# A change to a kernel

A Trainium2 kernel in raw Bass. Each change is traced through the code before it is run; then its result is given, and at the end why.

## The inputs

The reference program's inputs, by name, type and shape:

~~~text
x: float32 [4, 512, 64, 64]
L0_conv_norm_g: float32 [512]
L0_conv_norm_b: float32 [512]
L0_conv_in_proj_w: float32 [512, 128]
L0_conv_conv_w: float32 [256, 4]
L0_conv_conv_b: float32 [256]
L0_conv_x_proj_w: float32 [40, 256]
L0_conv_dt_proj_w: float32 [256, 8]
L0_conv_dt_proj_b: float32 [256]
L0_conv_A_log: float32 [256, 16]
L0_conv_D_param: float32 [256]
L0_conv_out_proj_w: float32 [128, 256]
L0_conv_proj_w: float32 [512, 512]
L0_conv_proj_b: float32 [512]
L0_conv_skip_scale: float32 [1]
L1_attn_Wq: float32 [512, 512]
L1_attn_bq: float32 [512]
L1_attn_Wk: float32 [512, 512]
L1_attn_bk: float32 [512]
L1_attn_Wv: float32 [512, 512]
L1_attn_bv: float32 [512]
L1_attn_Wo: float32 [512, 512]
L1_attn_bo: float32 [512]
L1_attn_temperature: float32 [1]
L1_ffn_weight: float32 [512, 512]
L1_ffn_bias: float32 [512]
~~~

## The kernel

This version passes the check below. Parts that the changes do not touch are left out, as marked.

~~~python
from contextlib import ExitStack
import numpy as np
import concourse.bass as bass
from concourse import mybir
F32 = mybir.dt.float32
BF16 = mybir.dt.bfloat16
ALU = mybir.AluOpType
ACT = mybir.ActivationFunctionType
P = 128
T = 512
KT = 4
NS = 16
NM = 2
# ... lines 14 to 16 left out
HR = 4
# ... lines 18 to 20 left out
def need(eng, sem, value):
    if isinstance(value, int) and value <= 0:
        return
    eng.wait_ge(sem, value)
def setup_stage(nc, io, k):
# ... lines 26 to 29 left out
    with ExitStack() as ctx:
        def sb(name, shape, dt=F32):
            return ctx.enter_context(nc.sbuf_tensor(name, shape, dt))
# ... lines 33 to 62 left out
        def _(sp):
            cols = lambda a: a.rearrange("(k p) -> p k", p=P)
            xp, n = io["x_proj_w"], 0
            NR = xp.shape[0] - 2 * NS
            loads = [
# ... lines 68 to 73 left out
                (k["b"][:, :], cols(io["norm_b"])), (k["pb"][:, :], cols(io["proj_b"])),
                (k["A"][:, :, :], io["A_log"].rearrange("(m p) s -> p m s", p=P)),
                (k["skip"][:, :], io["skip_scale"].rearrange("(a n) -> a n", a=1).broadcast_to([P, 1])),
# ... lines 77 to 80 left out
            for at in (0, 64, 96):
                sp.dma_start(raw_xp[at:at + 2 * NS, :], xp[NR:NR + 2 * NS, :]).then_inc(w_ld, 16)
# ... lines 83 to 93 left out
        def _(pool):
# ... lines 95 to 97 left out
            nc.gpsimd.memset(k["sel"][:, :, :], 0.0).then_inc(small, 1)
# ... lines 99 to 119 left out
            for n, (at, s0, one) in enumerate([(at, s0, one) for at in (0, 64, 96) for s0, one in ((0, 0.5), (NS, 1.0))]):
                pool.wait_ge(small, 5 + n)
                part = k["sel"][:, s0:s0 + NS, :]
                nc.gpsimd.affine_select(out=part, in_=part, compare_op=ALU.not_equal, fill=one, base=-at - s0,
                                        pattern=[[-1, NS], [0, P]], channel_multiplier=1).then_inc(small, 1)
# ... lines 125 to 136 left out
        def _(act):
            for n, (_, dst) in enumerate(turns):
                act.wait_ge(tr_ready, n + 1)
                scale = 0.5 if KT <= n < KT + NM else 1.0
                nc.scalar.activation(dst, tr[n % 2][:, :], ACT.Copy, scale=scale).then_inc(tr_copied, 1)
            act.wait_ge(w_ld, 16 * 17)
            act.wait_ge(consts, 8)
            nc.scalar.activation(k["A"][:, :, :], k["A"][:, :, :], ACT.Exp).then_inc(gn_act, 1)
            act.wait_ge(gn_act, 1)
            nc.scalar.activation(k["A"][:, :, :], k["A"][:, :, :], ACT.Copy, scale=-1.0).then_inc(gn_act, 1)
            nc.scalar.activation(k["cbh"][:, :], k["cb"][:, :], ACT.Copy, scale=0.5).then_inc(gn_act, 1)
            nc.scalar.activation(k["D"][:, :], k["D"][:, :], ACT.Copy, scale=0.5).then_inc(gn_act, 1)
# ... lines 149 to 151 left out
            nc.scalar.activation(k["gsc"][:, :], gv[:, :], ACT.Exp, scale=-0.5).then_inc(gn_act, 1)
        @block.vector
        def _(dve):
            dve.wait_ge(w_ld, 16 * 17)
            dve.wait_ge(consts, 8)
            for m in range(NM):
                for t in range(TAPS):
                    nc.vector.tensor_scalar(k["cdiag"][:, m, t, :], k["ident"][:, :], cw[:, m, t:t + 1],
                                            None, ALU.mult)
# ... lines 161 to 172 left out
            nc.vector.tensor_tensor(gv[:, :], ms[:, 0, :], ms[:, 0, :], ALU.mult).then_inc(ms_ready, 1)
# ... lines 174 to 178 left out
            nc.vector.tensor_tensor(gv[:, :], gm[:, 0, :], gm[:, 0, :], ALU.mult).then_inc(gn_step, 1)
# ... lines 180 to 182 left out
            nc.vector.scalar_tensor_tensor(out=k["gbi"][:, :], in0=gm[:, 0, :], scalar=-1.0,
                                           in1=k["gsc"][:, :], op0=ALU.mult, op1=ALU.mult)
def mamba_stage(nc, io, k, x1):
    x = io["x"]
    NBATCH, C, L = x.shape
    NT = L // T
    PAIRS = NBATCH // 2
    BODIES = NT * PAIRS
    CH = 2 * KT
    with ExitStack() as ctx:
        def sb(name, shape, dt=F32):
            return ctx.enter_context(nc.sbuf_tensor(name, shape, dt))
        def pb(name):
            return ctx.enter_context(nc.psum_tensor(name, [P, T], F32))
        def sem(name):
            return ctx.enter_context(nc.semaphore(name))
        xb = [sb(f"xb{j}", [P, KT, T]) for j in range(2)]
        xn = [sb(f"xn{j}", [P, KT, T]) for j in range(2)]
        sq = sb("sq", [P, KT, T])
        rs = sb("rs", [P, T])
# ... lines 203 to 209 stand in the diff
        rest = sb("rest", [P, T])
        parts = [sb(f"parts{j}", [P, T], BF16) for j in range(2)]
        ex = sb("ex", [P, NM, T])
        lnp = sb("lnp", [P, NM, T])
        lost = sb("lost", [P, T])
        rel = sb("rel", [P, NM, T])
        dt = [sb(f"dt{j}", [P, NM, T]) for j in range(2)]
        u = [sb(f"u{j}", [P, NM, T]) for j in range(2)]
        dbx = [sb(f"dbx{j}", [P, NM, T]) for j in range(2)]
# ... lines 219 to 228 stand in the diff
        P_ready, P_free, Q_ready, Q_free = sem("P_ready"), sem("P_free"), sem("Q_ready"), sem("Q_free")
        xg_ready, sq1_ready, rs1_ready, nm1_ready, xn_ready = (
            sem(s) for s in ("xg_ready", "sq1_ready", "rs1_ready", "nm1_ready", "xn_ready"))
        sq2_ready, rs2_ready, nm2_ready, yn_ready = (
            sem(s) for s in ("sq2_ready", "rs2_ready", "nm2_ready", "yn_ready"))
        ln_step = sem("ln_step")
        halo_in, halo_saved = sem("halo_in"), sem("halo_saved")
        xc_ready, zs_ready = sem("xc_ready"), sem("zs_ready")
        part_copied, rest_ready, parts_ready = sem("part_copied"), sem("rest_ready"), sem("parts_ready")
        abs_ready, ex_ready, ln_ready, lost_step, dt_ready, u_ready = (
            sem(s) for s in ("abs_ready", "ex_ready", "ln_ready", "lost_step", "dt_ready", "u_ready"))
        B_ready, C_ready, dbx_ready, cs_ready, dA_ready = (
            sem(s) for s in ("B_ready", "C_ready", "dbx_ready", "cs_ready", "dA_ready"))
        scan_done, st_saved, hc_ready, hc_used = (
            sem(s) for s in ("scan_done", "st_saved", "hc_ready", "hc_used"))
        y_used, yg_ready = sem("y_used"), sem("yg_ready")
        def prep_no(g, I, c, n):
            final = isinstance(I, int) and I == 2 * BODIES - 1
            return PREP * g + LN * (I + 1 + (c == KT - 1 and not final)) + n
        def ln1_no(I, n):
            return n if isinstance(I, int) and I == 0 else (PREP * KT + LN) * I - PREP + n
# ... lines 250 to 258 left out
        def bodies(eng, body):
            body(0, True, False)
            with eng.Fori(1, BODIES - 1) as i:
                body(i, False, False)
            body(BODIES - 1, False, True)
        def steps(i, first, last):
            for ch in range(CH):
                for s in range(NS):
                    yield (ch, s, CH * i + ch, 2 * i + ch // KT,
                           not (first and ch == 0), not (last and ch == CH - 1))
        @block.sync
        def _(sp):
# ... lines 271 to 280 left out
            with sp.Fori(0, BODIES - 1) as i:
# ... lines 282 to 284 left out
            for j in range(2):
                store(BODIES - 1, j)
        @block.tensor
        def _(pe):
            mm = nc.tensor.matmul
            def group(ready, free, n, bank, pairs):
                need(pe, free, n)
                last = len(pairs) - 1
                for a, (w, v) in enumerate(pairs):
                    ins = mm(bank[:, :], w, v, start=(a == 0), stop=(a == last))
# ... lines 295 to 297 left out
            def ln1(I, j, n):
                need(pe, *((xg_ready, KT * (I + 1)) if n == 0 else (sq1_ready, I + 1)))
                mean_of(P_ready, P_free, ln1_no(I, n), bP, xn[j] if n == 0 else sq)
            def prep(g, I, ch, n):
                c, j, q = ch % KT, ch // KT % 2, ch % 2
                no = prep_no(g, I, c, n)
                if n < 2:
                    if n == 0:
                        need(pe, xn_ready, KT * (I + 1))
                    group(P_ready, P_free, no, bP, [(k["w_in"][:, n * P:(n + 1) * P], xn[j][:, c, :])])
                elif n < 4:
                    m = n - 2
                    need(pe, P_free, prep_no(g, I, c, m) + 1)
                    need(pe, halo_in, g + 1)
                    group(P_ready, P_free, no, bP,
                          [(k["cdiag"][:, m, t, :], xi[:, m, t:t + T]) for t in range(TAPS)])
                elif n == 4:
                    need(pe, xc_ready, NM * (g + 1))
                    group(P_ready, P_free, no, bP, [(k["w_xp"][:, m, :], xc[q][:, m, :]) for m in range(NM)])
                else:
                    need(pe, P_free, prep_no(g, I, c, 4) + 1)
                    group(P_ready, P_free, no, bP, [(k["w_dt"][:, n - 5, :], dbc[:, :])])
            def gate(g, I, ch, m):
# ... lines 321 to 330 stand in the diff
                need(pe, hc_ready, NS * g + s + 1)
                for m in range(NM):
                    ins = mm(yp[m][:, :], k["ident"][:, :], hc[s % 2][:, m, :], start=(s == 0), stop=(s == NS - 1))
                ins.then_inc(hc_used, 1)
            def out(g, I):
                need(pe, yg_ready, g + 1)
# ... lines 337 to 350 left out
            def tail(s, g, I, c):
                if s == 1:
                    out(g, I)
                if c == KT - 1 and s in POST_PE:
                    post(I, POST_PE.index(s))
            def body(i, first, last):
                for ch, s, g, I, before, after in steps(i, first, last):
                    if s < NS - 2:
                        spread(NS * g + s + 2, s + 2, ch % 2)
                    elif after:
                        if s == NS - 2:
                            pe.wait_ge(parts_ready, g + 2)
                        spread(NS * g + s + 2, s + 2 - NS, (ch + 1) % 2)
                    if s >= 2:
                        total(g, s - 2)
                    if before:
                        tail(s, g - 1, 2 * i + (ch - 1) // KT, (ch - 1) % KT)
                    if after and s in PREP_PE:
                        prep(g + 1, 2 * i + (ch + 1) // KT, ch + 1, PREP_PE.index(s))
# ... lines 370 to 373 left out
                    if s == NS - 1:
                        total(g, NS - 2)
                        total(g, NS - 1)
            for n in range(LN):
                ln1(0, 0, n)
            for n in range(PREP):
                prep(0, 0, 0, n)
# ... lines 381 to 384 left out
            for s in range(NS):
                tail(s, CH * BODIES - 1, 2 * BODIES - 1, KT - 1)
        @block.scalar
        def _(act):
            A = nc.scalar.activation
            def ln1_scale(i, j, I, c):
                if c == 0:
                    act.wait_ge(x_ld[j], 16 * (i + 1))
                    if not (isinstance(I, int) and I < 2):
                        need(act, Q_free, out_no(KT * (I - 1) - 1, I - 2) + 1)
                at = bass.ds(i % PAIRS * (2 * KT) + j * KT + c, 1)
                A(xn[j][:, c, :], xb[j][:, c, :], ACT.Identity, scale=k["gsc"][:, at],
                  bias=k["gbi"][:, at]).then_inc(xg_ready, 1)
            def ln1_square(I, j):
                act.wait_ge(P_free, ln1_no(I, 0) + 1)
                if not (isinstance(I, int) and I < 2):
                    need(act, Q_ready, post_no(I - 2, 1) + 1)
                A(sq[:, :, :], xn[j][:, :, :], ACT.Square).then_inc(sq1_ready, 1)
            def rstd(ready, free, n, bank, done):
                act.wait_ge(ready, n + 1)
                A(rs[:, :], bank[:, :], ACT.Ln, bias=k["eps"][:, :]).then_inc(free, 1)
                act.wait_ge(free, n + 1)
                A(rs[:, :], rs[:, :], ACT.Exp, scale=-0.5).then_inc(done, 1)
            def affine(v, src, n, c, done):
                act.wait_ge(src, n)
                A(v[:, c, :], v[:, c, :], ACT.Identity, scale=k["g"][:, c:c + 1],
                  bias=k["b"][:, c:c + 1]).then_inc(done, 1)
            def prep(g, I, ch, n):
                no = prep_no(g, I, ch % KT, n)
                q = ch % 2
                act.wait_ge(P_ready, no + 1)
                if n < 2:
                    if n == 0:
                        need(act, halo_saved, g)
                    A(xi[:, n, HALO:], bP[:, :], ACT.Copy).then_inc(P_free, 1)
# ... lines 420 to 425 stand in the diff
                    A(th[:, m, :], bP[:, :], ACT.Tanh, scale=0.5, bias=k["cbh"][:, m:m + 1]).then_inc(P_free, 1)
                elif n == 4:
                    need(act, rest_ready, g)
                    A(dbc[:, :], bP[:, :], ACT.Copy).then_inc(P_free, 1)
# ... lines 430 to 441 stand in the diff
            def softplus(g):
                act.wait_ge(ex_ready, NM * (g + 1))
                need(act, dt_ready, g)
                A(lnp[:, :, :], ex[:, :, :], ACT.Ln, bias=1.0).then_inc(ln_ready, 1)
# ... lines 446 to 457 stand in the diff
                        act.wait_ge(Q_free, post_no(I, 0) + 1)
                        need(act, P_ready, ln1_no(I, 1) + 1)
                        A(sq[:, :, :], y2[:, :, :], ACT.Square).then_inc(sq2_ready, 1)
                    if s == 5:
                        rstd(Q_ready, Q_free, post_no(I, 1), bQ, rs2_ready)
                    if s in (8, 9):
                        for a in range(2):
                            affine(y2, nm2_ready, I + 1, 2 * (s - 8) + a, yn_ready)
            def body(i, first, last):
                for ch, s, g, I, before, after in steps(i, first, last):
                    n = NS * g + s
                    decay(n, s, ch % 2, 0, g)
                    decay(n, s, ch % 2, 1, g)
                    if s < NS - 1 or after:
                        c_copy(n + 1, (s + 1) % HR)
                    if before:
                        tail(s, g - 1, 2 * i + (ch - 1) // KT, (ch - 1) % KT)
                    if after and s in PREP_ACT:
                        prep(g + 1, 2 * i + (ch + 1) // KT, ch + 1, PREP_ACT.index(s))
                    if after and s == 11:
                        softplus(g + 1)
                    if s in Z_ACT:
                        gate(g, I, Z_ACT.index(s))
                    more = not (last and ch >= KT)
                    j = (ch // KT + 1) % 2
                    if ch % KT == 1 and more:
                        if s in (5, 6, 7, 9):
                            ln1_scale(i + (ch // KT), j, I + 1, (5, 6, 7, 9).index(s))
                        if s == 13:
                            ln1_square(I + 1, j)
                        if s == 14:
                            rstd(P_ready, P_free, ln1_no(I + 1, 1), bP, rs1_ready)
                    if ch % KT == 2 and s in (2, 5, 6, 9) and more:
                        affine(xn[j], nm1_ready, I + 2, (2, 5, 6, 9).index(s), xn_ready)
            for c in range(KT):
                ln1_scale(0, 0, 0, c)
            ln1_square(0, 0)
            rstd(P_ready, P_free, ln1_no(0, 1), bP, rs1_ready)
            for c in range(KT):
                affine(xn[0], nm1_ready, 1, c, xn_ready)
            for n in range(PREP):
                prep(0, 0, 0, n)
            softplus(0)
            c_copy(0, 0)
            bodies(act, body)
            for s in range(NS):
                tail(s, CH * BODIES - 1, 2 * BODIES - 1, KT - 1)
        @block.vector
        def _(dve):
            tt = nc.vector.tensor_tensor
            stt = nc.vector.scalar_tensor_tensor
            def centre(ready, free, n, bank, v):
                dve.wait_ge(ready, n + 1)
                tt(v[:, :, :], v[:, :, :], bank[:, :].unsqueeze(1).broadcast_to([P, KT, T]), ALU.subtract)\
                    .then_inc(free, 1)
            def prep(g, I, ch, n):
                no = prep_no(g, I, ch % KT, n)
                q = ch % 2
                if n in (2, 3):
                    m = n - 2
                    dve.wait_ge(P_free, no + 1)
                    stt(out=xc[q][:, m, :], in0=th[:, m, :], scalar=1.0, in1=xc[q][:, m, :],
                        op0=ALU.add, op1=ALU.mult).then_inc(xc_ready, 1)
                elif n >= 5:
                    m = n - 5
                    step = 2 * (NM * g + m)
                    dve.wait_ge(ex_ready, NM * g + m + 1)
                    nc.vector.tensor_scalar(lost[:, :], ex[:, m, :], 1.0, -1.0, ALU.add, ALU.add)\
                        .then_inc(lost_step, 1)
                    dve.wait_ge(lost_step, step + 1)
                    tt(lost[:, :], ex[:, m, :], lost[:, :], ALU.subtract).then_inc(lost_step, 1)
                    need(dve, dt_ready, g)
                    dve.wait_ge(lost_step, step + 2)
                    stt(out=rel[:, m, :], in0=bP[:, :], scalar=k["dtb"][:, m:m + 1], in1=lost[:, :],
                        op0=ALU.add, op1=ALU.max).then_inc(P_free, 1)
            def gate(g, I, m):
                dve.wait_ge(Q_free, z_no(g, I, m) + 1)
                stt(out=zs[:, m, :], in0=tz[:, m, :], scalar=1.0, in1=zs[:, m, :],
                    op0=ALU.add, op1=ALU.mult).then_inc(zs_ready, 1)
            def split_rest(g, q):
                dve.wait_ge(part_copied, 2 * g + 1)
                need(dve, parts_ready, g)
                stt(out=rest[:, :], in0=parts[q][:, :], scalar=k["later"][:, :], in1=dbc[:, :],
                    op0=ALU.mult, op1=ALU.add).then_inc(rest_ready, 1)
            def split_last(g, q):
                dve.wait_ge(part_copied, 2 * g + 2)
                tt(parts[q][96:P, :], rest[96:P, :], parts[q][96:P, :], ALU.subtract).then_inc(parts_ready, 1)
            def drive(n, s, q, g):
                if s == 0:
# ... lines 547 to 553 stand in the diff
                need(dve, st_saved, n - HR + 1)
# ... lines 555 to 561 stand in the diff
                if s == 0:
                    gate(g, I, 1)
                if s == 1:
                    dve.wait_ge(hc_used, NS * (g + 1))
                    for m in range(NM):
                        stt(out=yt[:, m, :], in0=xc[q][:, m, :], scalar=k["D"][:, m:m + 1], in1=yp[m][:, :],
                            op0=ALU.mult, op1=ALU.add).then_inc(y_used, 1)
                    dve.wait_ge(y_used, NM * (g + 1))
                    dve.wait_ge(zs_ready, NM * (g + 1))
                    if not (isinstance(g, int) and g == 0):
                        need(dve, Q_ready, out_no(g - 1, I if c else I - 1) + 1)
                    stt(out=yg[:, :, :], in0=yt[:, :, :], scalar=0.5, in1=zs[:, :, :],
                        op0=ALU.mult, op1=ALU.mult).then_inc(yg_ready, 1)
                if s == 2:
                    dve.wait_ge(Q_ready, out_no(g, I) + 1)
                    stt(out=y2[:, c, :], in0=xn[j][:, c, :], scalar=k["skip"][:, :], in1=bQ[:, :],
                        op0=ALU.mult, op1=ALU.add).then_inc(Q_free, 1)
                if c == KT - 1:
                    if s == 3:
                        dve.wait_ge(Q_free, post_no(I, 0))
                        centre(Q_ready, Q_free, post_no(I, 0), bQ, y2)
                    if s in (10, 11, 12, 13):
                        o = s - 10
                        no = post_no(I, LN + o)
                        dve.wait_ge(Q_ready, no + 1)
                        stt(out=xb[j][:, o, :], in0=bQ[:, :], scalar=k["pb"][:, o:o + 1], in1=xb[j][:, o, :],
                            op0=ALU.add, op1=ALU.add).then_inc(Q_free, 1)
            def body(i, first, last):
                for ch, s, g, I, before, after in steps(i, first, last):
                    n = NS * g + s
                    if s < NS - 1:
                        drive(n + 1, s + 1, ch % 2, g)
                    elif after:
                        drive(n + 1, 0, (ch + 1) % 2, g + 1)
                    scans(n, s, i % PAIRS * CH + ch)
                    if before:
                        tail(s, g - 1, 2 * i + (ch - 1) // KT, (ch - 1) % CH)
                    if after and s in PREP_DVE[2:]:
                        prep(g + 1, 2 * i + (ch + 1) // KT, ch + 1, PREP_DVE.index(s))
                    if after and s == 8:
                        split_rest(g + 1, (ch + 1) % 2)
                    if after and s == 10:
                        split_last(g + 1, (ch + 1) % 2)
                    if s == NS - 1:
                        gate(g, I, 0)
                    if ch % KT == 1 and s == 12 and not (last and ch >= KT):
                        centre(P_ready, P_free, ln1_no(I + 1, 0), bP, xn[(ch // KT + 1) % 2])
            centre(P_ready, P_free, ln1_no(0, 0), bP, xn[0])
            for n in range(PREP):
                prep(0, 0, 0, n)
            split_rest(0, 0)
            split_last(0, 0)
            drive(0, 0, 0, 0)
            bodies(dve, body)
            for s in range(NS):
                tail(s, CH * BODIES - 1, 2 * BODIES - 1, CH - 1)
        @block.gpsimd
        def _(pool):
            tt = nc.gpsimd.tensor_tensor
            def scaled(v, rsem, I, done):
                pool.wait_ge(rsem, I + 1)
                tt(v[:, :, :], v[:, :, :], rs[:, :].unsqueeze(1).broadcast_to([P, KT, T]), ALU.mult)\
                    .then_inc(done, 1)
            def halo(at):
                return k["halo"][:, bass.ds(at, 1), :, :].rearrange("p a m t -> p (a m) t")
            def prep_waits(s, g, I, c):
                if s == 1:
                    if not (isinstance(g, int) and g == 0):
                        pool.wait_ge(P_ready, prep_no(g - 1, I if c else I - 1, (c - 1) % KT, 3) + 1)
                        pool.wait_ge(halo_saved, g)
                if s == 4:
                    pool.wait_ge(P_free, prep_no(g, I, c, 1) + 1)
                    pool.wait_ge(halo_in, g + 1)
                if s == 8:
                    pool.wait_ge(P_free, prep_no(g, I, c, 4) + 1)
                    need(pool, cs_ready, NS * (g - 1))
                if s == 9:
                    pool.wait_ge(rest_ready, g + 1)
            def prep(s, g, c, at):
                p = parts[c % 2]
                if s == 1:
                    nc.gpsimd.tensor_copy(xi[:, :, 0:HALO], halo(at)).then_inc(halo_in, 1)
                if s == 4:
                    nc.gpsimd.tensor_copy(halo(at), xi[:, :, T:T + HALO]).then_inc(halo_saved, 1)
                if s == 8:
                    nc.gpsimd.tensor_copy(p[:, :], dbc[:, :]).then_inc(part_copied, 1)
                if s == 9:
                    nc.gpsimd.tensor_copy(p[:, :], rest[:, :]).then_inc(part_copied, 1)
            def step_size(g, I, c, q):
                pool.wait_ge(ln_ready, g + 1)
                pool.wait_ge(P_free, prep_no(g, I, c, 6) + 1)
                need(pool, dA_ready, NM * NS * (g - 1))
                tt(dt[q][:, :, :], lnp[:, :, :], rel[:, :, :], ALU.add).then_inc(dt_ready, 1)
                pool.wait_ge(dt_ready, g + 1)
                need(pool, dbx_ready, NS * (g - 1))
                tt(u[q][:, :, :], dt[q][:, :, :], xc[q][:, :, :], ALU.mult).then_inc(u_ready, 1)
            def weigh(n, s, at):
                pool.wait_ge(cs_ready, n + 1)
                need(pool, hc_used, n - 1)
                pool.wait_ge(scan_done, NM * (n + 1))
                tt(hc[s % 2][:, :, :], h[s % HR][:, :, :], cs[s % HR][:, :].unsqueeze(1).broadcast_to([P, NM, T]),
                   ALU.mult).then_inc(hc_ready, 1)
                kept = k["state"][:, bass.ds(at, 1), :].rearrange("p a (m s) -> p (a m) s", m=NM)
                nc.gpsimd.tensor_copy(kept[:, :, s:s + 1], h[s % HR][:, :, T - 1:T]).then_inc(st_saved, 1)
            def body(i, first, last):
                for ch, s, g, I, before, after in steps(i, first, last):
                    at = i % PAIRS * CH + ch
                    nxt = at + 1 if ch < CH - 1 else (i + 1) % PAIRS * CH
                    I1 = 2 * i + (ch + 1) // KT
                    if after:
                        prep_waits(s, g + 1, I1, (ch + 1) % KT)
                    weigh(NS * g + s, s, at)
                    if after:
                        prep(s, g + 1, (ch + 1) % KT, nxt)
                    if s == 6 and ch % KT == 0 and before:
                        scaled(y2, rs2_ready, I - 1, nm2_ready)
                    if after and s == 12:
                        step_size(g + 1, I1, (ch + 1) % KT, (ch + 1) % 2)
                    if ch % KT == 1 and s == 15 and not (last and ch >= KT):
                        scaled(xn[(ch // KT + 1) % 2], rs1_ready, I + 1, nm1_ready)
            scaled(xn[0], rs1_ready, 0, nm1_ready)
            for s in (1, 4, 8, 9):
                prep_waits(s, 0, 0, 0)
                prep(s, 0, 0, 0)
            step_size(0, 0, 0, 0)
            bodies(pool, body)
            scaled(y2, rs2_ready, 2 * BODIES - 1, nm2_ready)
NU_COLS = 128
HEADS = 8
PAIR = 16
QKV = 12
OF = 8
ROUND = 1.5 * 2 ** 23
# ... lines 695 to 721 left out
def attention_stage(nc, io, x1, out):
# ... lines 723 to 725 left out
    with ExitStack() as ctx:
        def sb(name, shape, dt=F32):
            return ctx.enter_context(nc.sbuf_tensor(name, shape, dt))
        def pb(name):
            return ctx.enter_context(nc.psum_tensor(name, [P, T], F32))
# ... lines 731 to 758 left out
        bl = pb("a_bl")
        pr = [pb("a_pr0"), pb("a_pr1")]
        bc, bg = pb("a_bc"), pb("a_bg")
        wb = [pb("a_wb0"), pb("a_wb1")]
# ... lines 763 to 776 left out
        def lnA_no(U, n):
            return n if isinstance(U, int) and U == 0 else 4 * U - LN + n
        def lnB_no(i, n):
            return 4 * i + (LN if isinstance(i, int) and i == NU - 1 else 2 * LN) + n
        def qkv_no(U, a):
            return a // 2 + (0 if isinstance(U, int) and U == 0 else 10 * U - OF // 2)
        def of_no(i, a):
            return 10 * i + (QKV // 2 if isinstance(i, int) and i == NU - 1 else QKV) + a // 2
# ... lines 785 to 792 left out
        def _(sp):
# ... lines 794 to 802 left out
            loads = [
# ... lines 804 to 813 left out
                (rtemp[:, :], io["attn_temperature"].rearrange("(a n) -> a n", a=1).broadcast_to([P, 1])),
# ... lines 815 to 819 left out
            def body(i, j, more):
                if more and not (isinstance(i, int) and i == NU - 2):
# ... lines 822 to 831 left out
        def _(pe):
            mm = nc.tensor.matmul
            def accumulate(bank, pairs):
                last = len(pairs) - 1
                for a, (wt, mv) in enumerate(pairs):
                    ins = mm(bank, wt, mv, start=(a == 0), stop=(a == last))
# ... lines 838 to 878 left out
            def feature_sums(U):
# ... lines 880 to 883 left out
                for at, src in ((0, q), (32, kx)):
                    for n in range(NB):
                        for c in range(KT):
                            row = at + n * HEADS + 2 * c
                            pairs.append((put[:, P - row:2 * P - row], src[:, c, n * W:(n + 1) * W]))
                accumulate(bg[:, W:2 * W], pairs)
            def dots(U, c):
                pe.wait_ge(prd_ready, KT * U + c + 1)
                for a in range(PAIR):
                    row = a * HEADS + 2 * c
                    ins = mm(bg[:, 0:W], put[:, P - row:2 * P - row], prd[c % 2][:, a, :],
# ... lines 895 to 917 left out
            def spread_w(i, c):
                if c == 0:
                    pe.wait_ge(w_ready, i + 1)
                for n in range(NB):
                    no = PAIR * i + NB * c + n
                    need(pe, wb_free, no - 1 if c or n else no)
                    for s in range(NB):
                        ins = mm(wb[n % 2][:, s * W:(s + 1) * W], spread[:, c, n * NB + s, :], w[:, :],
# ... lines 926 to 964 left out
            mm(bc[:, 0:2], M["mean"], fsum[:, :], start=True, stop=True).then_inc(fw_pe, 1)
# ... lines 966 to 975 left out
        def _(act):
            A = nc.scalar.activation
            def squareA(U):
                act.wait_ge(l_free, lnA_no(U, 0) + 1)
                if not (isinstance(U, int) and U == 0):
                    act.wait_ge(l_ready, lnA_no(U, 0))
                A(sq[:, :, :], qn[:, :, :], ACT.Square).then_inc(sqa, 1)
            def rstd(no, done, used, count):
                act.wait_ge(l_ready, no + 1)
                need(act, used, count)
                A(rs[:, :], bl[:, :], ACT.Ln, bias=eps[:, :]).then_inc(l_free, 1)
                act.wait_ge(l_free, no + 1)
                A(rs[:, :], rs[:, :], ACT.Exp, scale=-0.5).then_inc(done, 1)
            def qkv(U, a):
                b, o = a % 2, a % KT
                act.wait_ge(pr_ready[b], qkv_no(U, a) + 1)
                if a < 2 * KT:
                    if o == 0:
                        need(act, g_free, U)
                    A((q if a < KT else kx)[:, o, :], pr[b][:, :], ACT.Tanh, scale=0.5,
                      bias=(bqh if a < KT else bkh)[:, o:o + 1]).then_inc(pr_free[b], 1)
                else:
                    need(act, wb_free, PAIR * (U - 1) + NB * (o + 1))
                    A(v[:, o, :], pr[b][:, :], ACT.Identity, bias=bias["bv"][:, o:o + 1]).then_inc(pr_free[b], 1)
            def take_dots(U):
                act.wait_ge(prd_used, KT * (U + 1))
                need(act, w_ready, U)
                A(gs[:, :, :].rearrange("p a t -> p (a t)"), bg[:, 0:2 * W], ACT.Copy).then_inc(g_free, 1)
            def body(i, j, more):
# ... lines 1005 to 1009 left out
                A(al[:, :], csk[:, :], ACT.Tanh, scale=0.5).then_inc(al_ready, 1)
# ... lines 1011 to 1013 left out
                A(e[:, :], mx[:, :], ACT.Exp).then_inc(e_ready, 1)
# ... lines 1015 to 1018 left out
                A(sq[:, :, :], xf[:, :, :], ACT.Square).then_inc(sqb, 1)
# ... lines 1020 to 1022 left out
                for o in range(KT):
# ... lines 1024 to 1026 left out
                    A(y[:, o, :], pr[b][:, :], ACT.Identity, bias=bias["bf"][:, o:o + 1]).then_inc(pr_free[b], 1)
            act.wait_ge(w_ld, 16 * 15)
            A(bqh[:, :], bias["bq"][:, :], ACT.Copy, scale=0.5).then_inc(fw_act, 1)
            A(bkh[:, :], bias["bk"][:, :], ACT.Copy, scale=0.5).then_inc(fw_act, 1)
            act.wait_ge(fw, 5)
            A(y[:, :, :], wf[:, :, :], ACT.Sign, bias=fneg[:, :]).then_inc(fw_act, 1)
# ... lines 1033 to 1040 left out
        def _(dve):
            tt, ts, stt = nc.vector.tensor_tensor, nc.vector.tensor_scalar, nc.vector.scalar_tensor_tensor
            def centre(no, dst, src):
                dve.wait_ge(l_ready, no + 1)
                tt(dst[:, :, :], src[:, :, :], bl[:, :].unsqueeze(1).broadcast_to([P, KT, T]), ALU.subtract)\
                    .then_inc(l_free, 1)
            def centreA(U, j):
                if not (isinstance(U, int) and U == 0):
# ... lines 1049 to 1052 left out
            def sigmoid(U, a0, dst, done):
                for b in range(2):
                    dve.wait_ge(pr_free[b], qkv_no(U, a0 + 2 + b) + 1)
                ts(dst[:, :, :], dst[:, :, :], 0.5, 0.5, ALU.mult, ALU.add).then_inc(done, 1)
            def products(U, c):
# ... lines 1058 to 1060 left out
                for n in range(NB):
                    ins = tt(prd[c % 2][:, n * NB:(n + 1) * NB, :],
                             q[:, c, n * W:(n + 1) * W].unsqueeze(1).broadcast_to([P, NB, W]),
                             kx[:, c, :].rearrange("p (s t) -> p s t", s=NB), ALU.mult)
                ins.then_inc(prd_ready, 1)
            def chain(i, n):
                dve.wait_ge(c_ready, KT * i + n + 1)
                step = 7 * i
                if n == 0:
# ... lines 1070 to 1074 left out
                    tt(tk[:, :, :].rearrange("p a t -> p (a t)"), rec[:, :, :].rearrange("p a t -> p (a t)"),
                       bc[:, 2 * W:4 * W], ALU.mult).then_inc(c_free, 1)
                elif n == 1:
# ... lines 1078 to 1081 left out
                    ts(z[:, :], z[:, :], 1.0, rtemp[:, 0:1], ALU.min, ALU.mult).then_inc(csk_ready, 1)
                elif n == 2:
                    need(dve, e_ready, i)
                    dve.wait_ge(csk_ready, 2 * i + 2)
                    tt(mx[:, :], z[:, :], bc[:, 0:W], ALU.max).then_inc(c_step, 1)
                    dve.wait_ge(c_step, step + 3)
                    tt(mx[:, :], mx[:, :], bc[:, W:2 * W], ALU.max).then_inc(c_step, 1)
                    dve.wait_ge(c_step, step + 4)
                    tt(mx[:, :], mx[:, :], bc[:, 2 * W:3 * W], ALU.max).then_inc(c_free, 1)
                    dve.wait_ge(c_free, KT * i + 3)
                    tt(mx[:, :], z[:, :], mx[:, :], ALU.subtract).then_inc(zz_ready, 1)
                    dve.wait_ge(al_ready, i + 1)
                    stt(out=w1[:, :], in0=al[:, :], scalar=1.0, in1=rec[:, 1, :], op0=ALU.add, op1=ALU.mult)\
                        .then_inc(c_step, 1)
                else:
                    dve.wait_ge(e_ready, i + 1)
                    stt(out=w2[:, :], in0=gs[:, 0, :], scalar=0.5 * C, in1=e[:, :], op0=ALU.mult, op1=ALU.mult)\
# ... lines 1099 to 1101 left out
                    tt(w2[:, :], w1[:, :], w2[:, :], ALU.mult).then_inc(c_step, 1)
                    dve.wait_ge(c_step, step + 7)
                    dve.wait_ge(c_free, KT * i + 4)
                    if not (isinstance(i, int) and i == 0):
                        dve.wait_ge(wb_ready, PAIR * i)
                    tt(w[:, :], w2[:, :], rsum[:, :], ALU.mult).then_inc(w_ready, 1)
            def weigh(i, c):
                for n in range(NB):
# ... lines 1110 to 1115 left out
                    tt(prod[n % 2][:, :, :].rearrange("p s t -> p (s t)"), wb[n % 2][:, :], v[:, c, :], ALU.mult)\
# ... lines 1117 to 1125 left out
            def quantise(i):
# ... lines 1127 to 1131 left out
                ts(qd[:, :, :], qd[:, :, :], 7.0, ROUND, ALU.mult, ALU.add).then_inc(y_step, 1)
                dve.wait_ge(y_step, 2 * i + 2)
                ts(qd[:, :, :], qd[:, :, :], ROUND, 1.0 / 7.0, ALU.subtract, ALU.mult).then_inc(qd_ready, 1)
            def body(i, j, more):
# ... lines 1136 to 1151 left out
                if not (isinstance(i, int) and i == 0):
# ... lines 1153 to 1166 left out
            ts(fmean[:, :], bc[:, 0:2], 1.0 / C, None, ALU.mult).then_inc(fw, 1)
            dve.wait_ge(fw, 4)
            ts(fneg[:, :], fmean[:, 0:1], -1.0, None, ALU.mult).then_inc(fw, 1)
            nc.vector.reciprocal(rtemp[:, :], rtemp[:, :]).then_inc(fw, 1)
            dve.wait_ge(fw_act, 3)
            tt(y[:, :, :], y[:, :, :], wf[:, :, :], ALU.subtract).then_inc(fw, 1)
            dve.wait_ge(fw, 7)
            tt(y[:, :, :], wf[:, :, :], y[:, :, :], ALU.add).then_inc(fw, 1)
            dve.wait_ge(fw, 8)
            ts(wf[:, :, :], y[:, :, :], fmean[:, 1:2], None, ALU.mult).then_inc(fw, 1)
# ... lines 1177 to 1184 left out
        def _(pool):
            tt = nc.gpsimd.tensor_tensor
            def scaled(v_, rsem, n, done):
                pool.wait_ge(rsem, n)
                tt(v_[:, :, :], v_[:, :, :], rs[:, :].unsqueeze(1).broadcast_to([P, KT, T]), ALU.mult)\
                    .then_inc(done, 1)
            def prepareA(U, j):
                scaled(qn, rsa, U + 1, qn_ready)
                pool.wait_ge(qn_ready, U + 1)
                tt(X[j][:, :, :], X[j][:, :, :], qn[:, :, :], ALU.add).then_inc(r1_ready, 1)
            def add_up(i, c):
                for n in range(NB):
# ... lines 1197 to 1200 left out
                    tt(half[:, :, :], pr_[:, 0:2, :], pr_[:, 2:4, :], ALU.add).then_inc(half_ready, 1)
                    pool.wait_ge(half_ready, no + 1)
                    tt(up[:, c, n, :], half[:, 0, :], half[:, 1, :], ALU.add).then_inc(up_ready, 1)
            def finish(i):
                pool.wait_ge(qd_ready, i + 1)
                for o in range(KT):
                    tt(qd[:, o, :], qd[:, o, :], y[:, o, :], ALU.subtract).then_inc(ste_step, 1)
                pool.wait_ge(ste_step, 2 * KT * i + KT)
                for o in range(KT):
                    tt(qd[:, o, :], y[:, o, :], qd[:, o, :], ALU.add).then_inc(ste_step, 1)
                pool.wait_ge(ste_step, 2 * KT * (i + 1))
                for o in range(KT):
                    tt(qd[:, o, :], t2[:, o, :], qd[:, o, :], ALU.add).then_inc(res_ready, 1)
            def body(i, j, more):
                if more:
                    prepareA(i + 1, 1 - j)
                if not (isinstance(i, int) and i == 0):
# ... lines 1218 to 1225 left out
def constants(nc, ctx, NBATCH, C):
    def sb(name, shape, dt=F32):
        return ctx.enter_context(nc.sbuf_tensor(name, shape, dt))
    NX = NBATCH * KT
    return {
        "w_in": sb("w_in", [P, KT * P]), "w_xp": sb("w_xp", [P, NM, P]), "w_dt": sb("w_dt", [P, NM, P]),
        "w_out": sb("w_out", [P, NM, P]), "w_proj": sb("w_proj", [P, KT, C]),
        "cdiag": sb("cdiag", [P, NM, TAPS, P]), "sel": sb("sel", [P, 2 * NS, P], BF16),
# ... lines 1234 to 1236 left out
        "g": sb("g", [P, KT]), "b": sb("b", [P, KT]), "pb": sb("pb", [P, KT]), "skip": sb("skip", [P, 1]),
        "A": sb("A", [P, NM, NS]), "gsc": sb("gsc", [P, NX]), "gbi": sb("gbi", [P, NX]),
# ... lines 1239 to 1275 left out
~~~

## The check

Each version is built for the chip and then run in the instruction-level simulator with its race detector on. The run must end, and the outputs must be finite and agree with the reference within bounds. A version can fail by a data race, a semaphore race, a deadlock, NaN or inf, wrong values, a read of memory that it has not written, or a refusal by the build. The simulator fills memory that was never written with NaN and refuses most reads of bytes that still belong to an earlier tile.

## Change 1, to the kernel above

~~~diff
--- before.py
+++ after.py
@@ -203,7 +203,7 @@
         y2 = sb("y2", [P, KT, T])
         xi = sb("xi", [P, NM, HALO + T])
         th = sb("th", [P, NM, T])
-        tz = sb("tz", [P, NM, T])
+        tz = th
         xc = [sb(f"xc{j}", [P, NM, T]) for j in range(2)]
         zs = sb("zs", [P, NM, T])
         dbc = sb("dbc", [P, T])
@@ -219,10 +219,10 @@
         h = [sb(f"h{j}", [P, NM, T]) for j in range(HR)]
         cs = [sb(f"cs{j}", [P, T]) for j in range(HR)]
         hc = [sb(f"hc{j}", [P, NM, T]) for j in range(2)]
-        yt = sb("yt", [P, NM, T])
+        yt = ex
         yg = sb("yg", [P, NM, T])
-        dA = [pb(f"dA{m}") for m in range(NM)]
-        bB, bC = pb("bB"), pb("bC")
+        dA = [sb(f"dA{j}", [P, NM, T]) for j in range(2)]
+        bB, bC = [pb(f"bB{j}") for j in range(2)], [pb(f"bC{j}") for j in range(2)]
         yp = [pb(f"yp{m}") for m in range(NM)]
         bP, bQ = pb("bP"), pb("bQ")
         x_ld, x_st = [sem("xb_ld0"), sem("xb_ld1")], [sem("xb_st0"), sem("xb_st1")]
@@ -321,10 +321,10 @@
                 group(Q_ready, Q_free, z_no(g, I, m), bQ,
                       [(k["w_in"][:, (NM + m) * P:(NM + m + 1) * P], xn[ch // KT][:, ch % KT, :])])
             def spread(n, s, q):
-                need(pe, dbx_ready, n)
-                mm(bB[:, :], k["sel"][:, s, :], parts[q][:, :], start=True, stop=True).then_inc(B_ready, 1)
-                need(pe, cs_ready, n)
-                mm(bC[:, :], k["sel"][:, NS + s, :], parts[q][:, :], start=True, stop=True).then_inc(C_ready, 1)
+                need(pe, dbx_ready, n - 1)
+                mm(bB[s % 2][:, :], k["sel"][:, s, :], parts[q][:, :], start=True, stop=True).then_inc(B_ready, 1)
+                need(pe, cs_ready, n - 1)
+                mm(bC[s % 2][:, :], k["sel"][:, NS + s, :], parts[q][:, :], start=True, stop=True).then_inc(C_ready, 1)
             def total(g, s):
                 if s == 0:
                     need(pe, y_used, NM * g)
@@ -420,6 +420,7 @@
                 elif n < 4:
                     m = n - 2
                     need(act, xc_ready, NM * g + m)
+                    need(act, zs_ready, NM * g)
                     if not (isinstance(g, int) and g < 2):
                         need(act, y_used, NM * (g - 1))
                     A(xc[q][:, m, :], bP[:, :], ACT.Identity, bias=k["cb"][:, m:m + 1]).then_inc(ln_step, 1)
@@ -430,12 +431,15 @@
                 else:
                     m = n - 5
                     need(act, ln_ready, g)
+                    need(act, yg_ready, g)
                     A(ex[:, m, :], bP[:, :], ACT.Abs, bias=k["dtb"][:, m:m + 1]).then_inc(abs_ready, 1)
                     act.wait_ge(abs_ready, NM * g + m + 1)
                     A(ex[:, m, :], ex[:, m, :], ACT.Exp, scale=-1.0).then_inc(ex_ready, 1)
             def gate(g, I, m):
                 act.wait_ge(Q_ready, z_no(g, I, m) + 1)
                 need(act, zs_ready, NM * g + m)
+                if not (isinstance(g, int) and g == 2 * KT * BODIES - 1):
+                    act.wait_ge(xc_ready, NM * (g + 2))
                 need(act, yg_ready, g)
                 A(zs[:, m, :], bQ[:, :], ACT.Copy).then_inc(ln_step, 1)
                 A(tz[:, m, :], bQ[:, :], ACT.Tanh, scale=0.5).then_inc(Q_free, 1)
@@ -446,12 +450,12 @@
             def decay(n, s, q, m, g):
                 if s == 0 and m == 0:
                     act.wait_ge(dt_ready, g + 1)
-                need(act, scan_done, NM * n + m - 1)
-                A(dA[m][:, :], dt[q][:, m, :], ACT.Exp, scale=k["A"][:, m, s:s + 1]).then_inc(dA_ready, 1)
+                need(act, scan_done, NM * (n - 2) + m + 1)
+                A(dA[s % 2][:, m, :], dt[q][:, m, :], ACT.Exp, scale=k["A"][:, m, s:s + 1]).then_inc(dA_ready, 1)
             def c_copy(n, r):
                 act.wait_ge(C_ready, n + 1)
                 need(act, hc_ready, n - HR + 1)
-                A(cs[r][:, :], bC[:, :], ACT.Copy).then_inc(cs_ready, 1)
+                A(cs[r][:, :], bC[r % 2][:, :], ACT.Copy).then_inc(cs_ready, 1)
             def tail(s, g, I, c, end=False):
                 if c == KT - 1:
                     if s == 4:
@@ -547,7 +551,7 @@
                     dve.wait_ge(u_ready, g + 1)
                 dve.wait_ge(B_ready, n + 1)
                 need(dve, scan_done, NM * (n - 1))
-                tt(dbx[s % 2][:, :, :], u[q][:, :, :], bB[:, :].unsqueeze(1).broadcast_to([P, NM, T]), ALU.mult)\
+                tt(dbx[s % 2][:, :, :], u[q][:, :, :], bB[s % 2][:, :].unsqueeze(1).broadcast_to([P, NM, T]), ALU.mult)\
                     .then_inc(dbx_ready, 1)
             def scans(n, s, at):
                 dve.wait_ge(dbx_ready, n + 1)
@@ -555,7 +559,7 @@
                 for m in range(NM):
                     dve.wait_ge(dA_ready, NM * n + m + 1)
                     start = k["state"][:, bass.ds(at, 1), m * NS + s:m * NS + s + 1].rearrange("p a b -> p (a b)")
-                    nc.vector.tensor_tensor_scan(h[s % HR][:, m, :], dA[m][:, :], dbx[s % 2][:, m, :], start,
+                    nc.vector.tensor_tensor_scan(h[s % HR][:, m, :], dA[s % 2][:, m, :], dbx[s % 2][:, m, :], start,
                                                  ALU.mult, ALU.add).then_inc(scan_done, 1)
             def tail(s, g, I, ch):
                 j, q, c = ch // KT, ch % 2, ch % KT
~~~

### Trace

1. The hunks in order.
 - `tz = th`: the gate's tanh buffer becomes the prep's tanh buffer.
 - `yt = ex`: the output product shares the softplus buffer. `dA` goes from two PSUM banks to two SBUF tiles `[P, NM, T]`; `bB` and `bC` become two banks each.
 - PE `spread`: banks indexed by `s % 2`, waits on `dbx_ready` and `cs_ready` eased to `n - 1`.
 - ACT `prep`, n in (2, 3): new wait `zs_ready >= NM * g`.
 - ACT `prep`, n in (5, 6): new wait `yg_ready >= g`. ACT `gate`: new wait `xc_ready >= NM * (g + 2)`, except in the last chunk.
 - ACT `decay`: `dA[s % 2][:, m, :]`, wait `scan_done >= NM * (n - 2) + m + 1`. `c_copy`: reads `bC[r % 2]`.
 - DVE `drive`: reads `bB[s % 2]`. `scans`: reads `dA[s % 2][:, m, :]`.

2. Space. PSUM before: dA 2, bB, bC, yp 2, bP, bQ = 8 banks. After: bB 2, bC 2, yp 2, bP, bQ = 8, the eight banks of the Trainium skill's PSUM page. SBUF: `tz` and `yt` give back 2 × 4 KiB per partition, `dA` takes 2 × 4 KiB. Net zero.

3. Does PE overwrite a `bB` bank too early? `spread(n)` waits `dbx_ready >= n - 1`. `drive(n')` makes the count n' + 1, so n - 1 means `drive(n - 2)` completed, the previous reader of the same bank. For n = 2 the wait is 1, `drive(0)`. For n = 17, s = 1, the wait is 16, `drive(15)`, s = 15, odd as well. NS = 16 is even, so parity holds across chunks. `cs_ready >= n - 1` does the same for `bC`: `c_copy(n, r)` has r = n % 4, and r % 2 = n % 2. Closed.

4. Is `dA` reused safely? `scans` increments `scan_done` per m, so scan (n - 2, m) makes NM(n - 2) + m + 1, exactly what `decay` waits for. For n = 0 and 1 the values are not positive (m = 1, n = 1 gives 0) and `need` skips them; those are first uses. The scan waits `dA_ready >= NM * n + m + 1` before reading, so the bytes are written. Its tensor operands `dA` and `dbx` both start at partition 0 in SBUF, so the different-quadrant hazard does not arise. Closed.

5. Semaphore counts for the `th` alias. ACT `prep(G)` n = 2, 3 writes `th`; DVE `prep` reads it and increments `xc_ready`, so prep(G) complete means `xc_ready` = 2(G + 1). ACT `gate(g, m)` writes the same bytes as `tz`; DVE `gate` reads them and increments `zs_ready`, so chunk g complete means `zs_ready` = 2(g + 1).
 Which chunk issues which? ACT body in chunk g calls `prep(g + 1, ...)` under `if after and s in PREP_ACT`, and `gate(g, I, Z_ACT.index(s))`. DVE calls `gate(g, I, 0)` at `s == NS - 1` of chunk g, and m = 1 in `tail(s, g - 1, ...)` at s = 0 of chunk g + 1.

6. Question: can `prep(1)` n = 2 pass `need(act, zs_ready, NM * g)`? Its g is 1, so it needs `zs_ready >= 2`: both gates of chunk 0 finished on DVE. DVE `gate(0, 0)` waits `Q_free` to reach `z_no + 1`, which the ACT Tanh of `gate(0, 0)` increments. That ACT gate first waits `xc_ready >= NM * (0 + 2)` = 4. The prologue's `prep(0)` gave 2; the other 2 come from DVE `prep(1)` n = 2, 3, each after `P_free` from ACT `prep(1)`'s Tanh. So prep(1) waits for gate(0), and gate(0) waits for prep(1).
 The values of PREP_ACT and Z_ACT are left out. If prep comes first in ACT's stream, ACT stops on `zs_ready`, with gate(0) behind it. If gate comes first, ACT stops on `xc_ready` = 2 < 4, with prep(1) behind it. Both orders stop. The guard in `gate` exempts only g = 2·KT·BODIES - 1, and `need` skips only values <= 0; neither covers chunk 0. The only printed increments of these two semaphores are those of DVE.

7. Does the other side of the DVE order help? `gate(0, 1)` on DVE sits at s = 0 of chunk 1, after `drive(16)` with `dve.wait_ge(u_ready, g + 1)` = 2, which Pool reaches only in `step_size(1)` after `ln_ready >= 2`, hence after ACT's prep(1) and `softplus(1)`. So even without the `xc_ready` wait, `zs_ready` could not reach 2 before prep(1) had gone on. The cycle has a second path.

8. The `ex` alias. ACT `prep(1)` n = 5 needs `yg_ready >= 1`. DVE makes that 1 in `tail(1, 0, ...)`, run at s = 1 of chunk 1. Before it come `drive(16)` and the scans of chunk 1, which need `u_ready >= 2`, hence `dt_ready`, hence `P_free` from DVE `prep(1)` n = 6, which waits `ex_ready` from this same ACT prep. A separate cycle, reached only if step 6 were absent. In the first chunk `g = 0` the value is 0 and the wait is skipped, so the prologue runs through.

9. Is a fault met before this? In the prologue ACT does `prep(0)`: `zs_ready >= 0` and `yg_ready >= 0` are skipped, `softplus(0)` and `c_copy(0, 0)` follow, and the steps of chunk 0 start. In those steps the bank and `dA` accesses are ordered by steps 3 and 4. The `th` writes of prep(0) finish being read at `xc_ready` = 2, and the gate's wait for 4 keeps `tz` off them. `yt` is not written until chunk 1. Nothing printed shows an unordered access ahead of the stop. The prologue lines of PE's `spread` are left out; the formula for the first two values needs no wait.

10. Weighing. Banks, space and the `dA` and `bB` rotations hold. The alias waits are one chunk too strict: prep(G) is made to wait for gate(G - 1), and the gate for prep(G), on one in-order ACT stream. This stops in chunk 0 on every schedule, with DVE, Pool and PE starving behind ACT. The forecast is a hang.

Verdict before the run: it deadlocks (chance of passing: 3 in 100).

### Result

The version deadlocked.

~~~text
DeadlockException: Deadlock detected!
simulate(): machine quiescent with 47 timeline(s) still parked — deadlock:
  core 0 I-10687: parked on SemWait { wait: SyncWait { sync_type: semaphore, id: 149, ant_name: Some("dA_ready"), wait_mode: sem_ge_imm, wait_value: Some(9), wait_reg: None }, receive_overhead_ns: 7 }
  core 0 I-18160: parked on SemWait { wait: SyncWait { sync_type: semaphore, id: 153, ant_name: Some("hc_used"), wait_mode: sem_ge_imm, wait_value: Some(3), wait_reg: None }, receive_overhead_ns: 8 }
  core 0 I-25420: parked on SemWait { wait: SyncWait { sync_type: semaphore, id: 121, ant_name: Some("Q_free"), wait_mode: sem_ge_reg, wait_value: None, wait_reg: Some("SP_tmp_483") }, receive_overhead_ns: 0 }
  core 0 I-5139: parked on SemWait { wait: SyncWait { sync_type: semaphore, id: 135, ant_name: Some("zs_ready"), wait_mode: sem_ge_imm, wait_value: Some(2), wait_reg: None }, receive_overhead_ns: 8 }
[cut]
~~~

## Trying a fix

Step 6 found this fault: the message's `zs_ready` wait for 2 is ACT `prep(1)` at g = 1, with `gate(0)` behind it. The `dA_ready` 9 and `hc_used` 3 waits belong to step n = 4. Step 8's `yg_ready` wait has the same slip; the message is cut.

~~~diff
--- before.py
+++ after.py
@@ -421,5 +421,5 @@
                     m = n - 2
                     need(act, xc_ready, NM * g + m)
-                    need(act, zs_ready, NM * g)
+                    need(act, zs_ready, NM * (g - 1))
                     if not (isinstance(g, int) and g < 2):
                         need(act, y_used, NM * (g - 1))
@@ -432,5 +432,5 @@
                     m = n - 5
                     need(act, ln_ready, g)
-                    need(act, yg_ready, g)
+                    need(act, yg_ready, g - 1)
                     A(ex[:, m, :], bP[:, :], ACT.Abs, bias=k["dtb"][:, m:m + 1]).then_inc(abs_ready, 1)
                     act.wait_ge(abs_ready, NM * g + m + 1)
~~~

`prep(G)` runs in chunk G - 1, so the last `tz` and `yt` uses before it belong to chunk G - 2: counts NM * (G - 1) and G - 1. The `xc_ready` wait keeps `gate` behind `prep(g + 1)`, and `u_ready` keeps `yt` behind `softplus(g + 1)`. No space changes. The risk is the left-out `Z_ACT`: a gate placed before prep's n = 3 would deadlock again. The late DVE gates make that unlikely. Chance of passing: 88 in 100.

The patched version passed the check.

The run confirms the two eased waits together; the `yg_ready` hunk was not tested alone, and the patched version was not run on a chip. The patch cures the fault: `NM * (g - 1)` and `g - 1` still cover the last readers of the shared bytes. It gives up no part of the change. The forecast's "make that unlikely" guessed at the left-out `Z_ACT`; the pass shows that the gate's `xc_ready` wait can be met. The printed lines show no further place to mend.

## Why change 1 failed

The rule comes from the code: a wait must not need work that stands behind it on the same in-order queue. The Trainium skill calls ScalarE strict FIFO, so a chip would hang too.

Before the change, `tz` and `th`, and `yt` and `ex`, were separate tiles. `prep` and `gate` each needed only the wait for the readers of their own buffer, and neither had to wait for the other's.

The trace in hindsight. The forecast of a hang was right, and step 6 decided it; step 7 gave the second path, which alone suffices. The result settles step 6's open order: ACT is parked on `zs_ready`, so prep came first.

Step 10 is false in one phrase, "The alias waits are one chunk too strict", where it counts the gate's wait: `xc_ready >= NM * (g + 2)` is right and the patched version keeps it. Only `zs_ready` and `yg_ready` were a chunk too strict.

Step 8's second cycle on `yg_ready` was not run; the patched version does not have it, since it waits for `g - 1`. Step 6 handled the left-out PREP_ACT and Z_ACT values by taking both orders. Step 9's search stopped at the left-out lines of the PE prologue.

To carry over. When two buffers of a pipelined loop are merged and waits are added, set each wait's chunk number against the order of the two uses on the in-order engine; a prep that runs one chunk ahead may wait only for work that can finish without that prep. A gate that stands before it on ScalarE is not enough if the VectorE half of the gate needs the prep, as in step 7.
